# A change to a kernel

A Trainium2 kernel in raw Bass. Each change is traced through the code before it is run; then its result is given, and at the end why.

## The inputs

From the reference program:

~~~python
kernel_name = 'mk_decoder_postln_d2_seqx_r8_c8c1a5'
~~~

The reference program's inputs, by name, type and shape:

~~~text
x: float32 [8, 128, 128]
ctx_768: float32 [8, 120, 96]
L0_attn_W_qkv: float32 [768, 128]
L0_attn_W_proj: float32 [128, 256]
L0_attn_lambda_q1: float32 [8]
L0_attn_lambda_q2: float32 [8]
L0_attn_lambda_k1: float32 [8]
L0_attn_lambda_k2: float32 [8]
L0_xattn_Wq: float32 [128, 128]
L0_xattn_bq: float32 [128]
L0_xattn_Wk: float32 [96, 128]
L0_xattn_bk: float32 [128]
L0_xattn_Wv: float32 [96, 128]
L0_xattn_bv: float32 [128]
L0_ffn_router_w: float32 [128, 8]
L0_ffn_w1: float32 [8, 128, 512]
L0_ffn_w2: float32 [8, 512, 128]
L1_attn_Wqkv: float32 [16, 128, 24]
L1_attn_bqkv: float32 [16, 24]
L1_attn_Wout: float32 [128, 128]
L1_attn_bout: float32 [128]
L1_xattn_w_q: float32 [128, 1024]
L1_xattn_w_kv: float32 [96, 2048]
L1_xattn_w_out: float32 [1024, 128]
L1_xattn_b_out: float32 [128]
L1_ffn_router_w: float32 [128, 16]
L1_ffn_router_b: float32 [16]
L1_ffn_w1: float32 [16, 128, 256]
L1_ffn_b1: float32 [16, 256]
L1_ffn_w2: float32 [16, 256, 128]
L1_ffn_b2: float32 [16, 128]
~~~

## The kernel

This version passes the check below. Parts that the changes do not touch are left out, as marked.

~~~python
from contextlib import ExitStack
import numpy as np
import concourse.bass as bass
from concourse import mybir
F32 = mybir.dt.float32
BF16 = mybir.dt.bfloat16
ALU = mybir.AluOpType
ACT = mybir.ActivationFunctionType
AX = mybir.AxisListType
P = 128
B = 8
T = B * P
HALF = T // 2
L = 120
CD = 96
NH = 16
HD = 8
XD = 64
PAIRS = NH // 2
E0 = 8
F0 = 512 // P
E1 = 16
TOPK = 4
F1 = 256 // P
PARTS = 3
ROWS = PARTS * PARTS * HD
MROW = 96
EPS = 1e-5
RING = 4
BIG = -1e30
BANK_M0, BANK_M1, BANK_S, BANK_T, BANK_O = 0, 1, 2, 4, 6
C_ID, C_TRI, C_COSQ, C_SINQ, C_COSK, C_SINK, C_CS, C_CT = (P * n for n in range(8))
C_IOTA = 8 * P
C_R8 = C_IOTA + T
C_R16 = C_R8 + B * E0
C_EOFF = C_R16 + B * E1
C_SLOT = C_EOFF + B * E0
C_ALL = C_SLOT + E0
def constant_table():
# ... lines 40 to 45 left out
    cos, sin = np.tile(np.cos(angle), (NH, 1)), np.tile(np.sin(angle), (NH, 1))
# ... lines 47 to 58 left out
    def __init__(self, eng, sem):
        self.eng, self.sem, self.n = eng, sem, 0
    def __call__(self, ins):
        ins.then_inc(self.sem, 1)
        self.n = self.n + 1
    def wait(self):
        self.eng.wait_ge(self.sem, self.n)
    def enter(self, i, first, stride):
        self.entered, self.stride = self.n, stride
        self.n = (i - first) * stride + self.entered
        self.local = self.n
    def leave(self, times):
        self.n = self.entered + times * self.stride
def decoder_kernel(nc, d, out):
    with ExitStack() as ctx:
        def sb(name, shape, dt=F32):
            return ctx.enter_context(nc.sbuf_tensor(name, shape, dt))
        def sem(name):
            return ctx.enter_context(nc.semaphore(name))
        ps = ctx.enter_context(nc.psum_tensor("ps", [P, 8, 512], F32))
        con = sb("con", [P, C_ALL])
        identb, trib, onesb, causS, causT = (sb(n, [P, P], BF16) for n in ("identb", "trib", "onesb", "causS", "causT"))
        onesf = sb("onesf", [P, XD])
        xres = sb("xres", [P, B, P])
# ... lines 83 to 95 left out
        before = w2a[:].rearrange("p e f n -> p (e f n)")
# ... lines 97 to 123 left out
        arena = sb("arena", [P, 14976])
        def area(at, *shape, dt=F32, rows=P):
            n = int(np.prod(shape)) * (2 if dt == BF16 else 4) // 4
            a = arena[0:rows, at:at + n]
            if dt == BF16:
                a = a.bitcast(BF16)
            names = "abcd"[:len(shape)]
            return a.rearrange(f"p ({' '.join(names)}) -> p {' '.join(names)}",
                               **dict(zip(names[1:], shape[1:]))) if len(shape) > 1 else a
# ... lines 133 to 139 left out
        hid0 = area(12288, 2, 512)
        eout = area(13312, E0, P)
        slotrow = probs[:, 0, 0:8, :].rearrange("p a b -> p (a b)")
        qB = area(0, B, P)
        otall = area(0, PAIRS, T)
        qz = area(8192, 2, B, 2, P)
        kE = area(12288, 2, B * L)
        wE = area(14208, 2, 3, P)
        vE = w1a[0:L].rearrange("p e f -> p (e f)")[:, 0:2 * T].rearrange("p (s b n) -> p s b n", s=2, b=B)
        ptE = w2a[0:L].rearrange("p e f n -> p (e f n)").rearrange("p (s t n) -> p s t n", s=2, t=16)
        hid1 = area(0, 2, F1, T)
        free = w1a[:].rearrange("p e f -> p (e f)")[:, 2 * T:]
        w1s = free[:, 0:512].rearrange("p (s n) -> p s n", s=2)
        w2s = free[:, 512:1024].rearrange("p (s f n) -> p s f n", s=2, f=F1)
        b1s = free[:, 1024:1028].rearrange("p (s f) -> p s f", s=2)
        stackA = nc.dram_tensor("stackA", [2 * NH * PARTS * HD * 2 * T], BF16, kind="Internal")
        stackD = nc.dram_tensor("stackD", [2 * NH * PARTS * HD * T], BF16, kind="Internal")
        ident = con[:, C_ID:C_ID + P]
        def bank(n, k=1):
            return ps[:, n, :] if k == 1 else ps[:, n:n + k, :].rearrange("p a b -> p (a b)")
        def tiles(ap, n, w):
            return ap[:, 0:n * w].rearrange("p (a b) -> p a b", b=w)
        maxima_bank = bank(BANK_M0)[:, 0:P]
        def over(ap, n):
            return ap.unsqueeze(1).to_broadcast([ap.shape[0], n, ap.shape[1]])
        def half_of(ap, half):
            return ap[:, 4 * half:4 * half + 4, :]
        def early(n, k):
            return isinstance(n, int) and n < k
        def late_head(n, count):
            return isinstance(n, int) and n >= count
        def along(ap, n):
            return ap.unsqueeze(2).to_broadcast([ap.shape[0], ap.shape[1], n])
        ld_a, ld_b, ld_c, ld_l, ld_x, ld_r, ld_f, ld_d = (sem(f"ld_{n}") for n in "abclxrfd")
        zeros = sem("zeros")
        fixed = sem("fixed")
        tables = sem("tables")
        dchain, achain, pchain = sem("dchain"), sem("achain"), sem("pchain")
# ... lines 178 to 204 left out
        A, D = Heads("a", 0), Heads("d", NH // RING)
# ... lines 206 to 226 left out
        def _(sp):
            def load(dst, src, signal):
                sp.dma_start(dst, src).then_inc(signal, 16)
# ... lines 230 to 235 left out
            for dst, n in ((wqB, "wqB"), (wkB, "wkB"), (wvB, "wvB"), (bqB, "bqB"), (bkB, "bkB")):
                load(dst[:], d[n], ld_x)
            load(bvB[:], d["bvB"].to_broadcast([P, P]), ld_x)
            for n, name in enumerate(("lq1", "lq2", "lk1", "lk2")):
                load(lamin[:, n, :], d[name].to_broadcast([P, HD]), ld_l)
            load(xres[:], d["x"], ld_l)
            load(wproj0[:], d["wproj0"], ld_l)
# ... lines 243 to 246 left out
            for dst, n, w in ((bvD, "bvD", P), (boD, "boD", P), (boE, "boE", P), (rb1, "rb1", E1)):
                load(dst[:], d[n].to_broadcast([P, w]), ld_d)
            def keep(a, n, p, dst):
                sp.wait_ge((a.hi, a.mid, a.lo)[p], n + 1)
                sp.dma_start(dst, part[:, n, p, :]).then_inc(a.kept, 16)
            def load_stacks(a, h, slot, base, count):
                head = PARTS * HD * 2 * T
                sp.dma_start(keys_of[slot][0:ROWS], bass.AP(
                    base, h * head + count * head, [[0, PARTS], [2 * T, PARTS * HD], [1, 2 * T]])).then_inc(a.stack[slot], 16)
                for p in range(PARTS):
                    sp.dma_start(queries_of[slot][p * PARTS * HD:(p + 1) * PARTS * HD], bass.AP(
                        base, h * head + p * HD * 2 * T, [[0, PARTS], [2 * T, HD], [1, 2 * T]])
                    ).then_inc(a.stack[slot], 16)
            def move_maxima(a, made, slot):
                sp.wait_ge(a.mc, made)
                sp.dma_start(queries_of[slot][MROW:MROW + PARTS], mT[:, slot % 2, :]).then_inc(a.mrow[slot], 16)
            def heads(a, count, base):
                sp.wait_ge(a.kept, 16 * (12 if count == NH else 6))
                sp.wait_ge(zeros, 4)
                sp.wait_ge(fixed, 2 if count == NH else 11)
                for h in range(RING):
                    load_stacks(a, h, h, base, count)
                move_maxima(a, 1, 0)
                with sp.Fori(0, count // RING - 1) as i:
                    later = [sp.snap(i * RING + (u + RING)) for u in range(RING)]
                    made = [sp.snap(i * RING + (u + 2)) for u in range(RING)]
                    used = [sp.snap(i * (4 * RING) + 4 * (u + 1)) for u in range(RING)]
                    for u in range(RING):
                        move_maxima(a, made[u], (u + 1) % RING)
                        sp.wait_ge(a.st, used[u])
                        load_stacks(a, later[u], u, base, count)
                for u in range(RING - 1):
                    move_maxima(a, count - RING + u + 2, u + 1)
# ... lines 280 to 294 left out
            def weights(pair, slot):
                for n, name in enumerate(("wqE", "wkE", "wvE")):
                    rows = P if n == 0 else CD
                    sp.dma_start(wE[0:rows, slot, n, :], d[name][0:rows, bass.ds(pair * P, P)]).then_inc(e_w[slot], 16)
# ... lines 299 to 310 left out
            def up_weights(e, slot):
                sp.dma_start(w1s[:, slot, :], d["w1b"][bass.ds(e, 1), :, :]).then_inc(g_w1[slot], 16)
                sp.dma_start(b1s[:, slot, :], d["b1"][bass.ds(e, 1), :, :]).then_inc(g_w1[slot], 16)
            def down_weights(e, slot):
                sp.dma_start(w2s[:, slot, :, :], d["w2b"][bass.ds(e, 1), :, :, :]).then_inc(g_w2[slot], 16)
# ... lines 316 to 332 left out
        def _(pool):
            for n, (tile, value) in enumerate((
                    (stk[MROW:MROW + PARTS, :, :, :], 1.0), (late[MROW:MROW + PARTS, 1], 1.0),
                    (onesb[:], 1.0), (onesf[:], 1.0), (mhalf[:], -0.5), (vB[:, :, P:P + 1], 1.0), (vs[:], 0.0),
                    (vs[:, :, :, :, 16:17], 1.0))):
                nc.gpsimd.memset(tile, value).then_inc(fixed, 1)
                pool.wait_ge(fixed, n + 1)
            pch = Chain(pool, pchain)
            for n in range(4):
# ... lines 342 to 344 left out
            def values(a, h, slot, width):
                if width == 16:
                    return nc.gpsimd.tensor_copy(vs[:, slot, 0, :, 0:16], vall[:, :, bass.ds(h * 16, 16)])
                return nc.gpsimd.tensor_copy(
                    vs[:, slot, :, :, 0:8].rearrange("p c b d -> p b c d"),
                    vall[:, :, bass.ds(h * 16, 16)].rearrange("p b (c d) -> p b c d", c=2))
            def split_maxima(a, n, slot):
                pool.wait_ge(a.max, 4 * n + 4)
                if not early(n, 2):
                    pool.wait_ge(a.mt, n - 1)
                m, parts = negm[:, slot, :], mparts[:, slot]
                pch(nc.gpsimd.tensor_tensor(parts[:, 0, :], m, zero[:], ALU.add))
                pch.wait()
                pch(nc.gpsimd.tensor_tensor(mres[:], m, parts[:, 0, :], ALU.subtract))
                pch.wait()
                pch(nc.gpsimd.tensor_tensor(parts[:, 1, :], mres[:], zero[:], ALU.add))
                pch.wait()
                nc.gpsimd.tensor_tensor(parts[:, 2, :], mres[:], parts[:, 1, :], ALU.subtract).then_inc(a.msplit, 1)
            def add_outputs(a, n, slot):
                pool.wait_ge(a.div, n + 1)
                second = ot[:, slot, B:2 * B, :]
                pch(nc.gpsimd.tensor_tensor(second, second, along(lams[:, 5:6].to_broadcast([P, B]), 16), ALU.mult))
                pch.wait()
                nc.gpsimd.tensor_tensor(oall[:, :, bass.ds(n * 16, 16)], ot[:, slot, 0:B, :], second, ALU.add
                                        ).then_inc(a.norm, 1)
            def heads(a, count, width):
                def step(n, slot):
                    if not late_head(n, count):
                        if not early(n, 2):
                            pool.wait_ge(a.pv, n - 1)
                        values(a, n, slot, width).then_inc(a.vs, 1)
                    if a is A and not early(n, 2):
                        add_outputs(a, n - 2, slot)
                    if not late_head(n + 2, count):
                        split_maxima(a, n + 2, slot)
                pool.wait_ge(a.vall, 4 if width == 16 else 2)
                pool.wait_ge(zeros, 4)
                split_maxima(a, 0, 0)
                split_maxima(a, 1, 1)
                step(0, 0)
                step(1, 1)
                with pool.Fori(1, count // 2 - 1) as i:
                    pch.enter(i, 1, 2 * (3 + (a is A)))
                    for u in range(2):
                        step(i * 2 + u, u)
                    pch.leave(count // 2 - 2)
                for n in range(count - 2, count + (2 if a is A else 0)):
                    step(n, n % 2)
            def rsqrt(k, half):
                s = slice(4 * half, 4 * half + 4)
                pool.wait_ge(ln_var, 2 * k + half + 1)
                pch(nc.gpsimd.tensor_scalar(rstd[:, s], mv[:, s, 1], EPS, None, ALU.add))
                pch.wait()
                nc.gpsimd.tensor_tensor(rstd[:, s], rstd[:, s], mhalf[:, s], ALU.pow).then_inc(ln_rstd, 1)
            def add_bias(k, bias):
                pool.wait_ge(ln_xT, 2 * k)
                pool.wait_ge(ln_out, 2 * k)
                nc.gpsimd.tensor_tensor(xres[:], xres[:], over(bias[:], B), ALU.add).then_inc(resb, 1)
# ... lines 403 to 409 left out
            pool.wait_ge(A.norm, NH)
            nc.gpsimd.memset(vs[:, :, :, :, 8:9], 1.0).then_inc(fixed, 1)
            pool.wait_ge(f_up, E0)
            pool.wait_ge(fixed, 9)
            nc.gpsimd.memset(w1a[64:MROW], 0.0).then_inc(fixed, 1)
            pool.wait_ge(fixed, 10)
            nc.gpsimd.memset(late[MROW:MROW + PARTS, 1], 1.0).then_inc(fixed, 1)
            pool.wait_ge(fixed, 11)
            rsqrt(2, 0)
            rsqrt(2, 1)
# ... lines 420 to 430 left out
            pool.wait_ge(e_zero, 2)
            add_bias(4, boE)
            def pair_norm(n, slot):
                for g in range(4):
                    pool.wait_ge(e_rz, n * 4 + g + 1)
                    weights = probs[:, slot, 4 * g:4 * g + 4, 0:L]
                    nc.gpsimd.tensor_tensor(weights, weights, along(rzE[:, slot, 4 * g:4 * g + 4], L), ALU.mult
                                            ).then_inc(e_norm, 1)
            with pool.Fori(0, PAIRS // 2) as i:
                for u in range(2):
                    pair_norm(i * 2 + u, u)
            rsqrt(4, 0)
            rsqrt(4, 1)
            rsqrt(5, 0)
            rsqrt(5, 1)
        @block.tensor
        def _(pe):
            mm = nc.tensor.matmul
            def scores(a, n, slot, g, causal):
                if not early(4 * n + g, 2):
                    pe.wait_ge(a.max, 4 * n + g - 1)
                o = bank(BANK_S + g % 2)
                if causal:
                    mm(tiles(o, 4, P), identb[:], over(causS[:], 4), start=True, stop=False)
                for k in range(4):
                    c, b = divmod(4 * g + k, B)
                    last = mm(o[:, k * P:(k + 1) * P], queries_of[slot][0:MROW, c, b * P:(b + 1) * P],
                              keys_of[slot][0:MROW, c, b * P:(b + 1) * P], start=not causal, stop=not causal or k == 3)
                last.then_inc(a.s, 1)
            def scores_t(a, n, slot, g, causal):
                if not early(4 * n + g, 2):
                    pe.wait_ge(a.exp, 4 * n + g - 1)
                o = bank(BANK_T + g % 2)
                if causal:
                    mm(tiles(o, 4, P), identb[:], over(causT[:], 4), start=True, stop=False)
                for k in range(4):
                    c, b = divmod(4 * g + k, B)
                    last = mm(o[:, k * P:(k + 1) * P], keys_of[slot][0:MROW + PARTS, c, b * P:(b + 1) * P],
                              queries_of[slot][0:MROW + PARTS, c, b * P:(b + 1) * P],
                              start=not causal, stop=not causal or k == 3)
                last.then_inc(a.st, 1)
            def head_maxima(a, n, slot):
                pe.wait_ge(a.msplit, n + 1)
                if not early(n, 1):
                    pe.wait_ge(a.mc, n)
                mm(maxima_bank[0:PARTS * 16, :], mparts[:, slot % 2].rearrange("p a b -> p (a b)"), identb[:], start=True, stop=True).then_inc(a.mt, 1)
            def head_values(a, n, slot, pair):
                pe.wait_ge(a.vs, n + 1)
                pe.wait_ge(a.exp, 4 * n + 4)
                if not early(n, 2):
                    pe.wait_ge(a.ot, n - 1)
                for tile in range(16):
                    c, b = divmod(tile, B)
                    col = (c * 2 + b // 4) * P
                    last = mm(bank(BANK_O + slot % 2)[32 * (b % 4):32 * (b % 4) + 32, col:col + P],
                              vs[:, slot % 2, c if pair else 0, b, :], probs[:, slot % 2, tile, :], start=True, stop=True)
                last.then_inc(a.pv, 1)
            def head_token(a, n):
                pe.wait_ge(a.ot, n + 1)
                if not early(n, 1):
                    pe.wait_ge(a.div, n)
                for k in range(4):
                    last = nc.tensor.transpose(bank(BANK_M1)[:, k * P:(k + 1) * P], outT[:, k * P:(k + 1) * P], ident)
                last.then_inc(a.to, 1)
            def heads(a, count, pair, causal):
                def step(n, slot, turn):
                    ahead, after_ahead, before = ((slot + k) % RING for k in (1, 2, -1))
                    if not late_head(n + 2, count):
                        pe.wait_ge(a.stack[after_ahead], (a.turns + turn + (slot + 2) // RING) * 64)
                        scores(a, n + 2, after_ahead, 0, causal)
                        scores(a, n + 2, after_ahead, 1, causal)
                    if not late_head(n, count):
                        pe.wait_ge(a.mrow[slot], (a.turns + turn) * 16)
                        scores_t(a, n, slot, 0, causal)
                        scores_t(a, n, slot, 1, causal)
                    if not late_head(n + 1, count):
                        head_maxima(a, n + 1, ahead)
                    if not early(n, 1):
                        head_values(a, n - 1, before, pair)
                    if not late_head(n + 2, count):
                        scores(a, n + 2, after_ahead, 2, causal)
                        scores(a, n + 2, after_ahead, 3, causal)
                    if not late_head(n, count):
                        scores_t(a, n, slot, 2, causal)
                        scores_t(a, n, slot, 3, causal)
                    if not early(n, 1):
                        head_token(a, n - 1)
                for h in range(2):
                    pe.wait_ge(a.stack[h], (a.turns + 1) * 64)
                    for g in range(4):
                        scores(a, h, h, g, causal)
                head_maxima(a, 0, 0)
                for n in range(RING):
                    step(n, n, 1)
                if count > 2 * RING:
                    with pe.Fori(1, count // RING - 1) as i:
                        for u in range(RING):
                            step(i * RING + u, u, i + 1)
                for n in range(count - RING, count + 1):
                    step(n, n % RING, n // RING + 1)
            def finish(a, chunks, w):
                pe.wait_ge(a.norm, NH if chunks == 2 else PAIRS)
                per = 4 // chunks
                banks = (BANK_S, BANK_S + 1, BANK_T, BANK_T + 1)
                for g in range(B // per):
                    for k in range(per):
                        for c in range(chunks):
                            o = bank(banks[g])[:, (k * chunks + c) * P:(k * chunks + c + 1) * P]
                            last = nc.tensor.transpose(o, oall[:, g * per + k, c * P:(c + 1) * P], ident)
                    last.then_inc(a.post, 1)
                for half in range(2):
                    pe.wait_ge(a.postc, (half + 1) * B // per // 2)
                    for k in range(4):
                        b = 4 * half + k
                        for c in range(chunks):
                            last = mm(bank(BANK_O + half)[:, k * P:(k + 1) * P], oT[:, b, c, :],
                                      w[:, c, :] if chunks == 2 else w[:],
                                      start=c == 0, stop=c == chunks - 1)
                    last.then_inc(a.y, 1)
            def to_feature_half(k, half):
                pe.wait_ge(ln_out, 2 * k + half + 1)
                for j in range(4):
                    last = nc.tensor.transpose(bank(BANK_M0 + half)[:, j * P:(j + 1) * P], xres[:, 4 * half + j, :], ident)
                last.then_inc(ln_tp, 1)
            def to_feature(k):
                for half in range(2):
                    to_feature_half(k, half)
# ... lines 558 to 563 left out
            pe.wait_ge(ld_b, 16)
            pe.wait_ge(A.mul, 2)
            for g in range(4):
                for k in range(2):
                    b = 2 * g + k
                    last = mm(bank(g)[:, k * 256:(k + 1) * 256], xT[:, b * P:(b + 1) * P], wv0[:], start=True, stop=True)
                last.then_inc(A.vps, 1)
            pe.wait_ge(ld_x, 16 * 7)
            pe.wait_ge(A.mul, 4)
            for half in range(2):
                mm(bank(4 + half)[:, 0:480], wkB[:], ctxT[:, half * 480:(half + 1) * 480],
                   start=True, stop=True).then_inc(bkv, 1)
            for half in range(2):
                for k in range(4):
                    b = 4 * half + k
                    last = mm(bank(6 + half)[0:L, k * P:(k + 1) * P], ctxT[:, b * L:(b + 1) * L], wvB[:],
                              start=True, stop=True)
                last.then_inc(bkv, 1)
            pe.wait_ge(A.vall, 4)
            pe.wait_ge(bkvc, 4)
            pe.wait_ge(fixed, 8)
            pe.wait_ge(tables, 4)
            heads(A, NH, pair=False, causal=False)
            finish(A, 2, wproj0)
            to_feature(0)
            for half in range(2):
                pe.wait_ge(ln_xT, half + 1)
                mm(bank(BANK_S + half), wqB[:], xT[:, half * HALF:(half + 1) * HALF], start=True, stop=True).then_inc(b_q, 1)
            kb = before[:, 0:960]
            for half in range(2):
                pe.wait_ge(b_qc, half + 1)
                for k in range(4):
                    b = 4 * half + k
                    last = mm(bank(BANK_T + half)[:, k * L:(k + 1) * L], qB[:, b, :], kb[:, b * L:(b + 1) * L],
                              start=True, stop=True)
                last.then_inc(b_s, 1)
            for half in range(2):
                pe.wait_ge(b_exp, half + 1)
                for k in range(4):
                    last = nc.tensor.transpose(bank(BANK_S + half)[0:L, k * P:(k + 1) * P], probs[:, 0, 4 * half + k, 0:L],
                                               ident)
                last.then_inc(b_pt, 1)
            for g, (lo, hi) in enumerate(((0, 3), (3, 6), (6, 8))):
                o = bank((BANK_T, BANK_T + 1, BANK_O + 1)[g])
                pe.wait_ge(b_ptc, 1 if hi <= 4 else 2)
                for b in range(lo, hi):
                    last = mm(o[:, (b - lo) * 129:(b - lo + 1) * 129], probs[0:L, 1, b, :], vB[0:L, b, 0:129],
                              start=True, stop=True)
                last.then_inc(b_pv, 1)
            to_feature(1)
            pe.wait_ge(ld_r, 16 * 2)
            for b in range(B):
                pe.wait_ge(ln_xT, 2 + b // 4 + 1)
                last = mm(bank(BANK_S)[:, b * E0:(b + 1) * E0], xT[:, b * P:(b + 1) * P], rw0[:], start=True, stop=True)
            last.then_inc(f_log, 1)
            pe.wait_ge(f_one, 2)
            mm(bank(BANK_S + 1)[:, 0:B * E0], trib[:], smb[:, 0, :], start=True, stop=False)
            mm(bank(BANK_S + 1)[:, 0:B * E0], onesb[:], smb[:, 1, :], start=False, stop=True).then_inc(f_cnt, 1)
            pe.wait_ge(f_slot, 1)
            pe.wait_ge(f_part, 2)
            pe.wait_ge(f_mid, 2)
            pe.wait_ge(f_hi, 2)
            for b in range(B):
                pe.wait_ge(f_sel, b + 1)
                for half in range(2):
                    for p in range(PARTS):
                        last = mm(bank(BANK_O + half), xpart[:, p, b, :], sel[:, b, half * HALF:(half + 1) * HALF],
                                  start=b == 0 and p == 0, stop=b == B - 1 and p == PARTS - 1)
                if b == B - 1:
                    last.then_inc(f_xin, 1)
            for b in range(B):
                last = mm(bank(BANK_T + b // 4)[:, b % 4 * P:(b % 4 + 1) * P],
                          sm[:, 9, b:b + 1].to_broadcast([P, P]), ident, start=True, stop=True)
                if b % 4 == 3:
                    last.then_inc(f_srow, 1)
            pe.wait_ge(ld_f, 16 * 2)
            for e in range(E0 + 1):
                if e < E0:
# ... lines 642 to 644 left out
                    for f in range(F0):
                        last = mm(bank(BANK_S + e % 2)[:, f * P:(f + 1) * P], w1a[:, e, f * P:(f + 1) * P],
                                  xin[:, e * P:(e + 1) * P], start=True, stop=True)
                    last.then_inc(f_up, 1)
                if e > 0:
                    x = e - 1
                    pe.wait_ge(f_gelu, x + 1)
                    for f in range(F0):
                        last = mm(bank(BANK_M0 + x // 4)[:, x % 4 * P:(x % 4 + 1) * P], hid0[:, x % 2, f * P:(f + 1) * P],
                                  w2a[:, x, f, :], start=f == 0, stop=f == F0 - 1)
                    last.then_inc(f_dn, 1)
            pe.wait_ge(f_epart, 2)
            pe.wait_ge(f_selT, E0)
            for b in range(B):
                o = bank(BANK_O + b // 4)[:, b % 4 * P:(b % 4 + 1) * P]
                for e in range(E0):
                    for p in range(PARTS):
                        last = mm(o, selT[:, e, b * P:(b + 1) * P], epart[:, p, e, :],
                                  start=e == 0 and p == 0, stop=e == E0 - 1 and p == PARTS - 1)
                if b % 4 == 3:
                    last.then_inc(f_y, 1)
            pe.wait_ge(f_ehi, 2)
            to_feature(2)
            pe.wait_ge(f_r, 2)
            for t in range(2):
                for half in range(2):
                    pe.wait_ge(ln_xT, 4 + half + 1)
                    last = mm(bank(2 + 2 * t + half), wqkD[:, t, :], xT[:, half * HALF:(half + 1) * HALF],
                              start=True, stop=True)
                last.then_inc(D.qk, 1)
            for half in range(2):
                for k in range(4):
                    b = 4 * half + k
                    last = mm(bank(6 + half)[:, k * P:(k + 1) * P], xT[:, b * P:(b + 1) * P], wvD[:], start=True, stop=True)
                last.then_inc(D.vps, 1)
            pe.wait_ge(D.vall, 2)
            pe.wait_ge(D.full, 2)
            heads(D, PAIRS, pair=True, causal=True)
            finish(D, 1, woD)
            def project_queries(n, slot):
                if not early(n, 1):
                    pe.wait_ge(e_vc, n * 2)
                for half in range(2):
                    mm(bank(BANK_M0 + half), wE[:, slot, 0, :], xT[:, half * HALF:(half + 1) * HALF],
                       start=True, stop=True).then_inc(e_q, 1)
            def project_keys(n, slot):
                for half in range(2):
                    if not early(n, 1):
                        pe.wait_ge(e_qc, n * 4 + 2 * half + 2)
                    mm(bank(BANK_M0 + half)[:, 0:480], wE[0:CD, slot, 1, :], ctxT[:, half * 480:(half + 1) * 480],
                       start=True, stop=True).then_inc(e_k, 1)
            def project_values(n, slot):
                for half in range(2):
                    pe.wait_ge(e_kc, n * 2 + half + 1)
                    for k in range(4):
                        b = 4 * half + k
                        last = mm(bank(BANK_M0 + half)[0:L, k * P:(k + 1) * P], ctxT[:, b * L:(b + 1) * L],
                                  wE[0:CD, slot, 2, :], start=True, stop=True)
                    last.then_inc(e_v, 1)
            def project(n, slot, turn):
                pe.wait_ge(e_w[slot], turn * 48)
                project_queries(n, slot)
                project_keys(n, slot)
                project_values(n, slot)
            def pair_scores(n, slot, g):
                pe.wait_ge(e_kc, n * 2 + (2 if g >= 2 else 1))
                if not early(4 * n + g, 2):
                    pe.wait_ge(e_sub, n * 4 + g - 1)
                for k in range(4):
                    b, j = 2 * g + k // 2, k % 2
                    last = mm(bank(BANK_S + g % 2)[:, k * L:(k + 1) * L], qz[:, slot, b, j, :],
                              kE[:, slot, b * L:(b + 1) * L], start=True, stop=True)
                last.then_inc(e_s, 1)
            def pair_weights(n, slot, g):
                pe.wait_ge(e_norm, n * 4 + g + 1)
                if not early(4 * n + g, 2):
                    pe.wait_ge(e_ptc, n * 4 + g - 1)
                for k in range(4):
                    last = nc.tensor.transpose(bank(BANK_T + g % 2)[0:L, k * P:(k + 1) * P],
                                               probs[:, slot, 4 * g + k, 0:L], ident)
                last.then_inc(e_pt, 1)
            def pair_values(n, slot):
                pe.wait_ge(e_vc, n * 2 + 2)
                for half in range(2):
                    pe.wait_ge(e_ptc, n * 4 + 2 * half + 2)
                    if not early(n, 1):
                        pe.wait_ge(e_oc, n * 2 + half - 1)
                    for b in range(4 * half, 4 * half + 4):
                        for j in range(2):
                            last = mm(bank(BANK_O + half)[64 * j:64 * j + 64, b % 4 * P:(b % 4 + 1) * P],
                                      vE[:, slot, b, 64 * j:64 * j + 64], ptE[:, slot, 2 * b + j, :], start=True, stop=True)
                    last.then_inc(e_pv, 1)
            def pair_step(n, slot, turn, last=False):
                if last:
                    for g in range(4):
                        pair_weights(n, slot, g)
                else:
                    project(n + 1, 1 - slot, turn + slot)
                    for g in range(4):
                        pair_scores(n + 1, 1 - slot, g)
                        if g > 0:
                            pair_weights(n, slot, g - 1)
                    pair_weights(n, slot, 3)
                pair_values(n, slot)
# ... lines 749 to 774 left out
            def up_half(e, slot, turn, half):
                pe.wait_ge(g_w1[slot], turn * 32)
                for f in range(F1):
                    u = F1 * half + f
                    if not early(e, 1):
                        pe.wait_ge(g_gelu, e * 4 + u - 3)
                    mm(bank(BANK_S + u), w1s[:, slot, f * P:(f + 1) * P], xT[:, half * HALF:(half + 1) * HALF],
                       start=True, stop=True).then_inc(g_up, 1)
            def up(e, slot, turn):
                for half in range(2):
                    up_half(e, slot, turn, half)
            def down(e, slot, turn, first=False):
                banks = (BANK_M0, BANK_O)[slot]
                pe.wait_ge(g_w2[slot], turn * 16)
                for half in range(2):
                    pe.wait_ge(g_gelu, e * 4 + 2 * half + 2)
                    if not first:
                        pe.wait_ge(g_acc, e * 2 + half - 1)
                    for k in range(4):
                        b = 4 * half + k
                        for f in range(F1):
                            last = mm(bank(banks + half)[:, k * P:(k + 1) * P], hid1[:, slot, f, b * P:(b + 1) * P],
                                      w2s[:, slot, f, :], start=f == 0, stop=f == F1 - 1)
                    last.then_inc(g_dn, 1)
            for half in range(2):
                to_feature_half(4, half)
                pe.wait_ge(ln_xT, 8 + half + 1)
                up_half(0, 0, 1, half)
            for b in range(B):
                last = mm(bank(BANK_O)[:, b * E1:(b + 1) * E1], xT[:, b * P:(b + 1) * P], rw1[:], start=True, stop=True)
            last.then_inc(g_log, 1)
            down(0, 0, 1, first=True)
            up(1, 1, 1)
            pe.wait_ge(g_c, 1)
            for half in range(2):
                for k in range(4):
                    b = 4 * half + k
                    last = nc.tensor.transpose(bank(BANK_O + half)[0:E1, k * P:(k + 1) * P], sm[:, 11, b * E1:(b + 1) * E1],
                                               ident)
                last.then_inc(g_ct, 1)
            up(2, 0, 2)
            pe.wait_ge(g_ctc, 2)
            for half in range(2):
# ... lines 818 to 831 left out
        def _(act):
            ach = Chain(act, achain)
            def fn(o, i, f, **kw):
                return nc.scalar.activation(o, i, f, **kw)
            def part_hi(a, n, src):
                act.wait_ge(a.full, n + 1)
                fn(part[:, n, 0, :], src, ACT.Copy).then_inc(a.hi, 1)
            def part_mid(a, n, src):
                act.wait_ge(a.rest, n + 1)
                fn(part[:, n, 1, :], src, ACT.Copy).then_inc(a.mid, 1)
            def heads(a, count):
                def exponentials(n, slot, g):
                    act.wait_ge(a.st, 4 * n + g + 1)
                    if g == 0 and not early(n, 2):
                        act.wait_ge(a.pv, n - 1)
                    fn(probs[:, slot % 2, 4 * g:4 * g + 4, :], tiles(bank(BANK_T + g % 2), 4, P), ACT.Exp).then_inc(a.exp, 1)
                def copy_maxima(n, slot, moved):
                    act.wait_ge(a.mt, n + 1)
                    if not early(n, 2):
                        act.wait_ge(a.mrow[(slot - 2) % RING], (a.turns + moved) * 16)
                    fn(mT[:, slot % 2, :], maxima_bank[0:PARTS * 16, :], ACT.Copy).then_inc(a.mc, 1)
                def copy_outputs(n, slot):
                    act.wait_ge(a.pv, n + 1)
                    if not early(n, 1):
                        act.wait_ge(a.to, n)
                    fn(outT[:], bank(BANK_O + slot % 2), ACT.Copy).then_inc(a.ot, 1)
                def step(n, slot, turn):
                    if not late_head(n, count):
                        exponentials(n, slot, 0)
                        exponentials(n, slot, 1)
                    if not late_head(n + 1, count):
                        copy_maxima(n + 1, (slot + 1) % RING, turn if slot > 0 else turn - 1)
                    if not early(n, 1):
                        copy_outputs(n - 1, (slot - 1) % RING)
                    if not late_head(n, count):
                        exponentials(n, slot, 2)
                        exponentials(n, slot, 3)
                copy_maxima(0, 0, None)
                for n in range(RING):
                    step(n, n, 1)
                if count > 2 * RING:
                    with act.Fori(1, count // RING - 1) as i:
                        for u in range(RING):
                            step(i * RING + u, u, i + 1)
                for n in range(count - RING, count + 1):
                    step(n, n % RING, n // RING + 1)
            def finish(a, chunks):
                per = 4 // chunks
                banks = (BANK_S, BANK_S + 1, BANK_T, BANK_T + 1)
                for g in range(B // per):
                    act.wait_ge(a.post, g + 1)
                    o = oT[:, g * per:(g + 1) * per, 0:chunks, :]
                    fn(o, bank(banks[g]).rearrange("p (a b c) -> p a b c", b=chunks, c=P), ACT.Copy).then_inc(a.postc, 1)
            def feature_copy(k, half):
                act.wait_ge(ln_tp, 2 * k + half + 1)
                fn(xT[:, half * HALF:(half + 1) * HALF], bank(BANK_M0 + half), ACT.Copy).then_inc(ln_xT, 1)
            def feature_copies(k):
                for half in range(2):
                    feature_copy(k, half)
            def table_of(f):
                ach(fn(lams[:, 7:8], onesf[:, 0:1], f))
                ach.wait()
# ... lines 894 to 896 left out
            def values(g):
                act.wait_ge(A.vps, g + 1)
                fn(vall[:, 2 * g:2 * g + 2, :], bank(g).rearrange("p (a b) -> p a b", a=2), ACT.Copy).then_inc(A.vall, 1)
# ... lines 900 to 911 left out
            for half in range(2):
                act.wait_ge(bkv, half + 1)
                fn(kTB[:, half, :], bank(4 + half)[:, 0:480], ACT.Identity, bias=bkB[:, 0:1]).then_inc(bkvc, 1)
            act.wait_ge(fixed, 6)
            for half in range(2):
                act.wait_ge(bkv, 2 + half + 1)
# ... lines 918 to 927 left out
            for half in range(2):
                act.wait_ge(b_pt, half + 1)
                fn(probs[0:L, 1, 4 * half:4 * half + 4, :], tiles(bank(BANK_S + half)[0:L, :], 4, P), ACT.Copy).then_inc(b_ptc, 1)
            for half in range(2):
                act.wait_ge(ln_out, 2 + half + 1)
# ... lines 933 to 943 left out
            for half in range(2):
                act.wait_ge(f_srow, half + 1)
                fn(slotrow[:, half * HALF:(half + 1) * HALF], bank(BANK_T + half), ACT.Copy).then_inc(f_srowc, 1)
            def hi_part(half):
                act.wait_ge(f_dn, 4 * half + 4)
                fn(half_of(epart[:, 0], half), tiles(bank(BANK_M0 + half), 4, P), ACT.Copy).then_inc(f_ehi, 1)
            def mid_part(half):
                act.wait_ge(f_erest, half + 1)
                fn(half_of(epart[:, 1], half), half_of(eout, half), ACT.Copy).then_inc(f_emid, 1)
            for e in range(E0):
                act.wait_ge(f_up, e + 1)
                if e >= 2:
                    act.wait_ge(f_dn, e - 1)
                fn(hid0[:, e % 2, :], bank(BANK_S + e % 2), ACT.Gelu_apprx_tanh).then_inc(f_gelu, 1)
                if e == 5:
                    hi_part(0)
# ... lines 960 to 971 left out
            def copy_queries(n, slot):
                for half in range(2):
                    act.wait_ge(e_q, n * 2 + half + 1)
                    for j in range(2):
                        fn(qz[64 * j:64 * j + 64, slot, 4 * half:4 * half + 4, j, :],
                           tiles(bank(BANK_M0 + half)[64 * j:64 * j + 64, :], 4, P), ACT.Copy, scale=XD ** -0.5
                           ).then_inc(e_qc, 1)
            def copy_keys_values(n, slot):
                for half in range(2):
                    act.wait_ge(e_k, n * 2 + half + 1)
                    fn(kE[:, slot, half * 480:(half + 1) * 480], bank(BANK_M0 + half)[:, 0:480], ACT.Copy).then_inc(e_kc, 1)
                for half in range(2):
                    act.wait_ge(e_v, n * 2 + half + 1)
                    fn(vE[:, slot, 4 * half:4 * half + 4, :], tiles(bank(BANK_M0 + half)[0:L, :], 4, P),
                       ACT.Copy).then_inc(e_vc, 1)
            def copies(n, slot):
                copy_queries(n, slot)
                copy_keys_values(n, slot)
            def pair_exps(n, slot, g):
                act.wait_ge(e_sub, n * 4 + g + 1)
                tile = probs[:, slot, 4 * g:4 * g + 4, 0:L]
                fn(tile, tile, ACT.Exp).then_inc(e_exp, 1)
            def pair_weights(n, slot, g):
                act.wait_ge(e_pt, n * 4 + g + 1)
                if g == 0 and not early(n, 2):
                    act.wait_ge(e_pv, 2 * (n - 1))
                fn(ptE[:, slot, 4 * g:4 * g + 4, :], tiles(bank(BANK_T + g % 2)[0:L, :], 4, P), ACT.Copy).then_inc(e_ptc, 1)
            def pair_outputs(n):
                for half in range(2):
                    act.wait_ge(e_pv, n * 2 + half + 1)
                    fn(otall[:, bass.ds(n, 1), half * HALF:(half + 1) * HALF].rearrange("p a b -> p (a b)"),
                       bank(BANK_O + half), ACT.Copy).then_inc(e_oc, 1)
# ... lines 1004 to 1034 left out
            def gelus(e, slot, first=False):
                for half in range(2):
                    for f in range(F1):
                        u = F1 * half + f
                        act.wait_ge(g_up, e * 4 + u + 1)
                        if u == 0 and not first:
                            act.wait_ge(g_dn, e * 2 - 2)
                        fn(hid1[:, slot, f, half * HALF:(half + 1) * HALF], bank(BANK_S + u), ACT.Gelu,
                           bias=b1s[:, slot, f:f + 1]).then_inc(g_gelu, 1)
            for e in range(2):
# ... lines 1045 to 1057 left out
        def _(dve):
            dch = Chain(dve, dchain)
            tt, ts, stt = nc.vector.tensor_tensor, nc.vector.tensor_scalar, nc.vector.scalar_tensor_tensor
            def link(ins):
                dch(ins)
                dch.wait()
            def heads(a, count, finish_head):
                def maxima(n, slot, g):
                    dve.wait_ge(a.s, 4 * n + g + 1)
                    if g == 0 and not early(n, 2):
                        dve.wait_ge(a.msplit, n - 1)
                    nc.vector.tensor_reduce(negm[:, slot % 2, 4 * g:4 * g + 4], tiles(bank(BANK_S + g % 2), 4, P),
                                            AX.X, ALU.max, negate=True).then_inc(a.max, 1)
                def step(n, slot):
                    ahead = (slot + 2) % RING
                    if not late_head(n + 2, count):
                        maxima(n + 2, ahead, 0)
                        maxima(n + 2, ahead, 1)
                    if not early(n, 2):
                        finish_head(n - 2, slot % 2)
                    if not late_head(n + 2, count):
                        maxima(n + 2, ahead, 2)
                        maxima(n + 2, ahead, 3)
                for h in range(2):
                    for g in range(4):
                        maxima(h, h, g)
                for n in range(RING):
                    step(n, n)
                if count > 2 * RING:
                    with dve.Fori(1, count // RING - 1) as i:
                        dch.enter(i, 1, RING)
                        for u in range(RING):
                            step(i * RING + u, u)
                        dch.leave(count // RING - 2)
                for n in range(count - RING, count + 2):
                    step(n, n % RING)
            def finish_a(n, slot):
                dve.wait_ge(A.to, n + 1)
                if not early(n, 2):
                    dve.wait_ge(A.norm, n - 1)
                o = tiles(bank(BANK_M1), 16, 32)
                link(nc.vector.reciprocal(rz[:], o[:, :, 16]))
                tt(ot[:, slot], o[:, :, 0:16], along(rz[:], 16), ALU.mult).then_inc(A.div, 1)
            def finish_d(n, slot):
                dve.wait_ge(D.to, n + 1)
                o = tiles(bank(BANK_M1), 16, 32)
                link(nc.vector.reciprocal(rz[:], o[:, :, 8]))
                tt(oall[:, :, bass.ds(n * 16, 16)].rearrange("p b (c d) -> p c b d", c=2),
                   o[:, :, 0:8].rearrange("p (c b) d -> p c b d", c=2),
                   along(rz[:], 8).rearrange("p (c b) d -> p c b d", c=2), ALU.mult).then_inc(D.div, 1)
            def ln_stats(k, half):
                s = range(4 * half, 4 * half + 4)
                for b in s:
                    dch(nc.vector.bn_stats(bst[:, b, :], racc[:, b, :]))
                dch.wait()
                for b in s:
                    last = nc.vector.bn_aggr(mv[:, b, :], bst[:, b, :])
                    if b < s[-1]:
                        dch(last)
                last.then_inc(ln_var, 1)
            def ln_apply(k, half):
                s = range(4 * half, 4 * half + 4)
                dve.wait_ge(ln_rstd, 2 * k + half + 1)
                for b in s:
                    last = ts(xres[:, b, :], racc[:, b, :], mv[:, b, 0:1], rstd[:, b:b + 1], ALU.subtract, ALU.mult)
                    if b < s[-1]:
                        dch(last)
                last.then_inc(ln_out, 1)
# ... lines 1126 to 1130 left out
            def rotary(n, t0, cos, sin):
                mine, other = (t0, t0 + 2) if n % 2 == 0 else (t0 + 2, t0)
                for k, (at, table) in enumerate(((mine, cos), (other, sin))):
                    last = tt(rope[:, 2 * n + k, :].rearrange("p (a b) -> p a b", b=P),
                              bank(at, 2).rearrange("p (a b) -> p a b", b=P), over(con[:, table:table + P], B), ALU.mult)
                    if k == 0:
                        dch(last)
                last.then_inc(A.mul, 1)
            def rest_part(a, n):
                dve.wait_ge(a.hi, n + 1)
                tt(rope[:, 2 * n + 1, :], rope[:, 2 * n, :], part[:, n, 0, :], ALU.subtract).then_inc(a.rest, 1)
            def low_part(a, n):
                dve.wait_ge(a.mid, n + 1)
                tt(part[:, n, 2, :], rope[:, 2 * n + 1, :], part[:, n, 1, :], ALU.subtract).then_inc(a.lo, 1)
            def rotate(n):
                dve.wait_ge(A.qk, 2 if n < 2 else 4)
                rotary(n, 0 if n < 2 else 4, *((C_COSQ, C_SINQ) if n < 2 else (C_COSK, C_SINK)))
# ... lines 1148 to 1172 left out
            for half in range(2):
                dve.wait_ge(b_q, half + 1)
                ts(qB[:, 4 * half:4 * half + 4, :], tiles(bank(BANK_S + half), 4, P), bqB[:, 0:1], float(P) ** -0.5,
                   ALU.add, ALU.mult).then_inc(b_qc, 1)
            for half in range(2):
                dve.wait_ge(b_s, half + 1)
                s = tiles(bank(BANK_T + half), 4, L)
                nc.vector.tensor_reduce(negm[:, 0, 4 * half:4 * half + 4], s, AX.X, ALU.max).then_inc(b_max, 1)
                dve.wait_ge(b_max, half + 1)
# ... lines 1182 to 1205 left out
            def by_token(n):
                return sm[:, n, 0:B * E0].rearrange("p (b e) -> p b e", e=E0)
            def by_expert(ap):
                return ap.rearrange("p (e b) -> p b e", b=B)
# ... lines 1210 to 1309 left out
            def b16(n):
                return sm[:, n, :].rearrange("p (b e) -> p b e", e=E1)
# ... lines 1312 to 1316 left out
            dch.wait()
            tt(b16(0), b16(5), top[:, :, 0:1].to_broadcast([P, B, E1]), ALU.subtract).then_inc(g_sub, 1)
            fourth = top[:, :, TOPK - 1:TOPK].to_broadcast([P, B, E1])
            dch(tt(b16(2), b16(5), fourth, ALU.is_gt))
# ... lines 1321 to 1335 left out
            def accumulate(e, slot, half):
                banks = (BANK_M0, BANK_O)[slot]
                dve.wait_ge(g_dn, e * 2 + half + 1)
                dve.wait_ge(g_acc, e * 2 + half + 1)
                for k in range(4):
                    b = 4 * half + k
                    last = stt(racc[:, b, :], bank(banks + half)[:, k * P:(k + 1) * P],
                               sm[:, 11, bass.ds(b * E1 + e, 1)], racc[:, b, :], ALU.mult, ALU.add)
                    if k < 3:
                        dch(last)
                last.then_inc(g_acc, 1)
# ... lines 1347 to 1364 left out
def kernel(**inputs):
# ... lines 1366 to 1371 left out
    def pair_order(w):
        n = w.shape[1]
        return w.reshape(PAIRS, 2, n, HD).transpose(2, 0, 3, 1).reshape(n, P)
# ... lines 1375 to 1403 left out
    for name, v in arrays.items():
        v = np.ascontiguousarray(v)
        feed[f"in_{name}"] = v
        d[name] = nc.dram_tensor(f"in_{name}", v.shape, mybir.dt.from_np(v.dtype), kind="ExternalInput").ap()
    out = nc.dram_tensor("out", (P, B, P), F32, kind="ExternalOutput").ap()
# ... lines 1409 to 1412 left out
~~~

## The check

Each version is built for the chip and then run in the instruction-level simulator with its race detector on. The run must end, and the outputs must be finite and agree with the reference within bounds. A version can fail by a data race, a semaphore race, a deadlock, NaN or inf, wrong values, a read of memory that it has not written, or a refusal by the build. The simulator fills memory that was never written with NaN and refuses most reads of bytes that still belong to an earlier tile.

## Change 1, to the kernel above

~~~diff
--- before.py
+++ after.py
@@ -155,6 +155,7 @@
         stackA = nc.dram_tensor("stackA", [2 * NH * PARTS * HD * 2 * T], BF16, kind="Internal")
         stackD = nc.dram_tensor("stackD", [2 * NH * PARTS * HD * T], BF16, kind="Internal")
         ident = con[:, C_ID:C_ID + P]
+        fill = onesb[:].unsqueeze(1).to_broadcast([P, 4, P])
         def bank(n, k=1):
             return ps[:, n, :] if k == 1 else ps[:, n:n + k, :].rearrange("p a b -> p (a b)")
         def tiles(ap, n, w):
@@ -446,6 +447,9 @@
         @block.tensor
         def _(pe):
             mm = nc.tensor.matmul
+            def keep_busy(count, at):
+                for _ in range(count):
+                    mm(bank(at), onesb[:], fill, start=True, stop=True)
             def scores(a, n, slot, g, causal):
                 if not early(4 * n + g, 2):
                     pe.wait_ge(a.max, 4 * n + g - 1)
@@ -529,6 +533,7 @@
                 for n in range(count - RING, count + 1):
                     step(n, n % RING, n // RING + 1)
             def finish(a, chunks, w):
+                keep_busy(6, BANK_T)
                 pe.wait_ge(a.norm, NH if chunks == 2 else PAIRS)
                 per = 4 // chunks
                 banks = (BANK_S, BANK_S + 1, BANK_T, BANK_T + 1)
@@ -579,12 +584,15 @@
                     last = mm(bank(6 + half)[0:L, k * P:(k + 1) * P], ctxT[:, b * L:(b + 1) * L], wvB[:],
                               start=True, stop=True)
                 last.then_inc(bkv, 1)
+            pe.wait_ge(fixed, 8)
+            keep_busy(36, BANK_M0)
             pe.wait_ge(A.vall, 4)
             pe.wait_ge(bkvc, 4)
             pe.wait_ge(fixed, 8)
             pe.wait_ge(tables, 4)
             heads(A, NH, pair=False, causal=False)
             finish(A, 2, wproj0)
+            keep_busy(10, BANK_T)
             to_feature(0)
             for half in range(2):
                 pe.wait_ge(ln_xT, half + 1)
@@ -610,6 +618,7 @@
                     last = mm(o[:, (b - lo) * 129:(b - lo + 1) * 129], probs[0:L, 1, b, :], vB[0:L, b, 0:129],
                               start=True, stop=True)
                 last.then_inc(b_pv, 1)
+            keep_busy(10, BANK_M1)
             to_feature(1)
             pe.wait_ge(ld_r, 16 * 2)
             for b in range(B):
@@ -620,6 +629,7 @@
             mm(bank(BANK_S + 1)[:, 0:B * E0], trib[:], smb[:, 0, :], start=True, stop=False)
             mm(bank(BANK_S + 1)[:, 0:B * E0], onesb[:], smb[:, 1, :], start=False, stop=True).then_inc(f_cnt, 1)
             pe.wait_ge(f_slot, 1)
+            keep_busy(8, BANK_M0)
             pe.wait_ge(f_part, 2)
             pe.wait_ge(f_mid, 2)
             pe.wait_ge(f_hi, 2)
@@ -664,6 +674,7 @@
                 if b % 4 == 3:
                     last.then_inc(f_y, 1)
             pe.wait_ge(f_ehi, 2)
+            keep_busy(10, BANK_S)
             to_feature(2)
             pe.wait_ge(f_r, 2)
             for t in range(2):
@@ -677,6 +688,7 @@
                     b = 4 * half + k
                     last = mm(bank(6 + half)[:, k * P:(k + 1) * P], xT[:, b * P:(b + 1) * P], wvD[:], start=True, stop=True)
                 last.then_inc(D.vps, 1)
+            keep_busy(40, BANK_M0)
             pe.wait_ge(D.vall, 2)
             pe.wait_ge(D.full, 2)
             heads(D, PAIRS, pair=True, causal=True)
@@ -796,6 +808,7 @@
                             last = mm(bank(banks + half)[:, k * P:(k + 1) * P], hid1[:, slot, f, b * P:(b + 1) * P],
                                       w2s[:, slot, f, :], start=f == 0, stop=f == F1 - 1)
                     last.then_inc(g_dn, 1)
+            keep_busy(10, BANK_T)
             for half in range(2):
                 to_feature_half(4, half)
                 pe.wait_ge(ln_xT, 8 + half + 1)
~~~

### Trace

1. Hunks in order.
 - `fill`: a [P, 4, P] zero-step view of `onesb`, bf16.
 - `keep_busy(count, at)`: `count` matmuls over one whole bank, `start=True, stop=True`, with no increment.
 - `finish`: 6 matmuls into BANK_T (bank 4) before `a.norm`; runs for A and for D.
 - Before `A.vall`: a wait `fixed >= 8`, then 36 matmuls into BANK_M0 (bank 0).
 - After `finish(A, 2, wproj0)`: 10 into bank 4.
 - Before `to_feature(1)`: 10 into BANK_M1 (bank 1).
 - After `f_slot`: 8 into bank 0.
 - Before `to_feature(2)`: 10 into BANK_S (bank 2).
 - Before `D.vall`: 40 into bank 0.
 - Before `to_feature_half(4, half)`: 10 into bank 4.

2. Operands. `onesb` is [P, P] bf16 in SBUF, and `fill` has 4*128 = 512 moving columns. The output is 512 fp32, or 2048 bytes, exactly one bank. The zero-step moving view has the same form as `over(causS[:], 4)`, which goes with a 3-D output `tiles(o, 4, P)`. Here the output `bank(at)` is 2-D [P, 512]. The element counts agree, 128 x 512 on both sides. Whether the builder also compares ranks is not shown and the Trainium skill does not say, so a small doubt about the build remains.

3. Is `onesb` written before its first read? The memset list on the Pool engine holds `onesb` as entry n=2, and each memset is followed by `pool.wait_ge(fixed, n + 1)`. `fixed` reaches 3 with it and 8 after all eight. The first `keep_busy` follows `pe.wait_ge(fixed, 8)`, and later calls are after it in the PE stream. That closes the operand read.

4. `finish` for A, bank 4. ACT reads bank 4 in `exponentials` for g=0 and g=2. The last is n=15, g=2, giving `a.exp` 63, and g=3 gives 64. At step n=16, `head_values(15)` waits `a.exp >= 4*15+4 = 64`. All reads are complete before the six matmuls. The transposes that follow write the same bank from the same engine, and matmuls complete in program order. For D, `head_values(7)` waits 32 likewise, and D's chunks=1 path uses banks 2 and 3 for its transposes. Both calls are ordered.

5. The 36 matmuls into bank 0. The last writer of bank 0 before them is `for g in range(4): ... mm(bank(g)[:, k*256:...], xT..., wv0[:])` followed by `last.then_inc(A.vps, 1)`. For g=0 this is b=0 and b=1, filling all 512 columns of bank 0. The reader is ACT: `act.wait_ge(A.vps, g + 1)`, then `fn(vall[:, 2*g:2*g+2, :], bank(g)..., ACT.Copy).then_inc(A.vall, 1)`. For g=0 ACT reads bank 0 and raises `A.vall` to 1. The question is whether PE has observed `A.vall >= 1`, or anything implying it, before overwriting bank 0.

6. PE waits between the g=0 projection and the new matmuls, in order: `ld_x >= 112`, `A.mul >= 4`, `fixed >= 8`. Then come 36 matmuls, and only then `pe.wait_ge(A.vall, 4)`. `ld_x` comes from SP loads of weights. `fixed` comes from Pool memsets with no wait on ACT in front of them. Neither mentions `vall`.

7. Could `A.mul >= 4` carry it? `A.mul` is raised by DVE in `rotary`, once per n. `rotate(n)` waits only for `A.qk`, 2 for n<2 and 4 otherwise, which are PE increments. The products go to `rope[:, 2*n+k]`, distinct rows for each n, so no visible hazard makes `rotate(3)` wait for ACT. A path would need DVE to wait for an ACT instruction issued after `values(0)`, for instance `a.hi` in `rest_part`, before `rotate(3)`. The order of those calls is in left-out lines (900 to 911 and 1148 to 1172). No printed line supplies the path. `A.mul 4` is required for banks 4 to 7, which the bkv projections reuse, and the guard for banks 0 to 3 is `A.vall >= 4`, placed just before `heads`.

8. Could the later bkv reads supply it? ACT copies bkv results and raises `bkvc`, yet `bkvc >= 4` is also waited for after the 36 matmuls. PE merely increments `bkv`. So this insertion sits ahead of both ACT signals. On the visible edges, the PE write of bank 0 and the ACT read in `values(0)` are unordered. The Trainium skill's page "PSUM — Partial Sum Buffer" says that a TensorE write and a ScalarE read of one bank and quadrant at once is a collision; without overlap in time, the ones product (128.0) could still replace the values.

9. After `finish(A)`, bank 4. ACT reads it as g=2 in `finish`, raising `postc` to 3. With per=2, PE's half=1 waits `postc >= 2*4//2 = 4`. Bank 4 is free, and bank T's next use is the cross scores on PE.

10. Bank 1 before `to_feature(1)`. Its last reader is `feature_copy(0, 1)`, raising `ln_xT` to 2. PE waited `ln_xT >= half + 1 = 2` for the query projection. This one is ordered. The b_pv results live in banks 4, 5 and 7 and are untouched.

11. Bank 0 after `f_slot`. `feature_copy(1, 0)` raises `ln_xT` to 3; the router loop waits 3 for b<4 and 4 for b>=4. Ordered. Bank 2 before `to_feature(2)`: the last Gelu reading it is e=6, `f_gelu` 7, and PE waited 8 at x=7. Ordered, and the combined outputs stay in banks 6 and 7.

12. The 40 into bank 0 before `D.vall`. `feature_copy(2, 0)` raises `ln_xT` to 5, awaited before the q/k projections. Those fill banks 2 to 5 and values fill 6 and 7, so bank 0 holds nothing live. The contrast with step 5 is clear: A's values did occupy bank 0.

13. The last 10 into bank 4. ACT's `pair_weights` reads close at `e_ptc >= 4n+4` in `pair_values`. The output projection that follows is among lines 749 to 774, left out, so its banks are unseen. No finding rests on it.

14. Added waits: `fixed >= 8` is reachable without PE, since Pool's memsets come first. No deadlock arises, and no semaphore gains an increment.

15. Weighing: the 36 matmuls into bank 0 ahead of `A.vall` overwrite ACT's source for `values(0)` with no visible ordering. This is the first fault met and a race detector should report it whatever the timing. The remaining doubt is a hidden DVE-to-ACT dependency before `A.mul` 4, with the operand rank and the unseen block-E projection as smaller doubts. The forecast is a data race on PSUM bank 0.

Verdict before the run: it fails with a data race (chance of passing: 24 in 100).

### Result

The version failed with a data race.

~~~text
PsumBankConflict: PSUM bank conflict (core 0): PE WRITE(ps) and the earlier Activation READ(ps) both use PSUM bank 0, partitions 0-31, and nothing orders them: the earlier instruction is Activation instruction #8 and engine PE is only synchronized with Activation instructions through #5.
Prior Instruction I-4041 : ACT Activation wait:S[a_vps]>=1 out=[dt.float32@vall_set:[[2048, 128], [1, 512]]] in=[dt.float32@ps_set:[[4096, 128], [1, 512]], 0, 1, 0] func=ActivationFunctionType.Copy  update:S[a_vall]++1
Current Instruction I-899 :  PE Matmult wait:S[fixed]>=8 out=[dt.float32@ps_set:[[4096, 128], [1, 512]]] in=[dt.bfloat16@onesb_set:[[128, 128], [0, 4], [1, 128]], dt.bfloat16@onesb_set:[[128, 128], [1, 128]]] start_tensor_calc=True stop_tensor_calc=True tile_size=(128, 128) tile_position=(0, 0) 
~~~

## Trying a fix

Step 5 names this fault. PE I-899 is the first matmul of `keep_busy(36, BANK_M0)`, waiting only `fixed >= 8`. Activation #8, I-4041, is `values(0)` reading bank 0. PE is synchronized through #5. The repair needs `A.vall >= 1`; waiting for 4 would order reads of other banks too.

~~~diff
--- before.py
+++ after.py
@@ -586,4 +586,5 @@
                 last.then_inc(bkv, 1)
             pe.wait_ge(fixed, 8)
+            pe.wait_ge(A.vall, 1)
             keep_busy(36, BANK_M0)
             pe.wait_ge(A.vall, 4)
~~~

`values(0)` raises `A.vall` to 1 when its read of bank 0 ends; the later increments come from the same engine in order, so the count is unambiguous. Its input count `A.vps` is raised earlier in the PE stream, so no cycle arises. The other printed fillers have ordered banks. The remaining risk is the last filler into bank 4: the preceding output projection is left out, and its reader might still be using that bank. Chance of passing: 82 in 100.

The patched version passed the check.

The run confirms that the race is gone and shows no other fault; the patched version was not run on a chip. The patch cures the fault: `pe.wait_ge(A.vall, 1)` orders the bank 0 read before the fillers, and all 36 stay. It gives up the fillers' overlap with the wait for that first copy. The passing run includes the other fillers, none of them tested alone, and the printed code shows no further place to mend.

## Why change 1 failed

Two engines' accesses to one PSUM bank and quadrant must be ordered; the rule comes from the Trainium skill's page "PSUM — Partial Sum Buffer" and the check's message. Before the change, the first later PE write to that bank was `head_maxima` into `maxima_bank`, behind `pe.wait_ge(A.vall, 4)`.

A chip is exposed too: overlapping accesses raise `PSUM_COLLISION` and the colliding reader mostly gets wrong data. How often the timing brings this about is not run.

The trace in hindsight. The forecast before the first run was right, and steps 5 and 6 decided it. Step 7 left open a path through `A.mul` in left-out lines; the message settles it, since PE is synchronized with ACT only through #5. The operand-rank doubt of step 2 is settled for the build: the patched version keeps the zero-step operand and passed. Step 13 left the output projection's banks unseen; the patched version keeps that hunk, and the check found no fault there. The trace named no second fault.

To carry over. When filler matmuls are inserted into a PE stream, find the last accesses, reads and writes, of the target bank by the other engines and check that the PE waits ahead of the filler, directly or through another engine, order it after them; a wait that protects a later real write does not cover a filler placed ahead of it.
